# A change to a kernel

A Trainium2 kernel in raw Bass. Each change is traced through the code before it is run; then its result is given, and at the end why.

## The inputs

The reference program's inputs, by name, type and shape:

~~~text
L0_attn_x: float32 [8, 512, 256]
L0_attn_w_qkv: float32 [256, 768]
L0_attn_w_out: float32 [256, 256]
L0_attn_decay_param: float32 [16]
L0_ffn_router_w: float32 [32, 256]
L0_ffn_router_b: float32 [32]
L0_ffn_gate_w: float32 [32, 192, 256]
L0_ffn_up_w: float32 [32, 192, 256]
L0_ffn_down_w: float32 [32, 256, 192]
L0_ffn_shared_gate_w: float32 [192, 256]
L0_ffn_shared_up_w: float32 [192, 256]
L0_ffn_shared_down_w: float32 [256, 192]
~~~

## The kernel

This version passes the check below. Parts that the changes do not touch are left out, as marked.

~~~python
import concourse.bass as bass
from concourse import mybir
from contextlib import ExitStack
def moe_block(nc, x, w_qkv, w_out, decay_param, router_w, router_b, gate_w, up_w, down_w,
              shared_gate_w, shared_up_w, shared_down_w, w_late, out):
    f32, f16, i32, u32 = mybir.dt.float32, mybir.dt.float16, mybir.dt.int32, mybir.dt.uint32
    ALU = mybir.AluOpType
    ACT = mybir.ActivationFunctionType
    AX = mybir.AxisListType
    P = 128
    NB, S, H = x.shape
    T = NB * S
    NT = T // P
    TS = S // P
    HC = H // P
    HEADS = decay_param.shape[0]
    D = H // HEADS
    E, I, _ = gate_w.shape
    K = 4
    LN_EPS = 1e-5
    DEN_EPS = 1e-6
    IC = I - P
    GU = 2 * I
    GUW = HC * 2 * GU
    DNW = 4 * H
    EW = GUW + DNW
    NE = E + 1
    PREP = 3
    EARLY = PREP * NB
    ROUTED = T * K // P + E - 1
    TILES = NT + ROUTED
    ROUND = 4
    DEEP = 16
    XG = 7
    BATCH = 8
    LISTED = (ROUTED + BATCH - 1) // BATCH * BATCH
    CAP = T + P
    ROW = 2 * H + 32
    ID_AT, SHARE_AT, EXP_AT = 2 * H, 2 * H + 8, 2 * H + 16
    SCALE = 1.8
    xv = x.rearrange("b (j p) h -> b p j h", p=P)
    ctx = ExitStack()
    with ctx:
        def sb(name, shape, dt):
            return ctx.enter_context(nc.sbuf_tensor(name, shape, dt))
        def ps(name, shape, dt=f32):
            return ctx.enter_context(nc.psum_tensor(name, shape, dt))
        def sem(name):
            return ctx.enter_context(nc.semaphore(name))
        ACCS = 3
        xrow = nc.dram_tensor("xrow_scratch", [T, ROW // 2], f32, kind="Internal").ap()
        xlist = nc.dram_tensor("xlist_scratch", [E * CAP, ROW // 2], f32, kind="Internal").ap()
        acc = [nc.dram_tensor(f"acc{n}_scratch", [T + P, H], f32, kind="Internal").ap() for n in range(ACCS)]
# ... lines 54 to 57 left out
        pad_block = nc.dram_tensor("pad_scratch", [P, ROW // 2], f32, kind="Internal").ap()
# ... lines 59 to 61 left out
        W = sb("W", [P, NE * EW], f16)
        LATE = (NE - EARLY) * EW // 2
        late = W[:, EARLY * EW:NE * EW].bitcast(f32)
        ARENA = 8448
        arena = sb("arena", [P, ARENA], f32)[:, :]
        def carver(region, size):
            at = [0]
            def carve(words):
                a = at[0]
                at[0] += words
                assert at[0] <= size, (at[0], size)
                return region[:, a:at[0]]
            return carve
# ... lines 75 to 79 left out
        kphi = [carve(S) for _ in range(HC)]
        qks = [carve(S) for _ in range(HC)]
        qphi = [carve(S) for _ in range(HC)]
        ksum = [carve(S) for _ in range(HC)]
        kvsum = [carve(S) for _ in range(HC)]
        attn_words = carve(HC * S)
# ... lines 86 to 102 left out
        STAGES = 2
        PART_AT = [0, GU, 2 * GU, 2 * GU + 2 * H]
        PARTS = len(PART_AT) - 1
# ... lines 106 to 114 left out
        STAGED = PREP * (3 * H + HC * (I + IC))
# ... lines 116 to 139 left out
        before = sb("before", [P, P], f16)
# ... lines 141 to 153 left out
        LISTS = 4
# ... lines 155 to 167 left out
        head_sums = blockones.rearrange("p (h d) -> p h d", d=D)[:, :, 0]
        headsel = x1_sb[0:HEADS, 1, :]
        ones_row = x1_sb[0:1, 2, 0:P]
        rw_nat = x1_sb[0:E, 0, :]
        rb_row = x1_sb[0:1, 3, 0:E]
        psT = [ps(f"psT{n}", [P, 512]) for n in range(3)]
        psK = ps("psK", [P, S])
        psQ = ps("psQ", [P, S])
        psV = ps("psV", [P, S])
        psD = ps("psD", [P, 2, S])
        psX = [psT[0][:, 0:H].bitcast(f16), psT[1][:, 0:H].bitcast(f16)]
        psG = [psK, psQ]
        psN = [psK, psQ]
        psA = [bank[:, 0:3 * P // 2].bitcast(f16) for bank in (psV, psT[2])]
        psY = [psD[:, 0, 0:H], psD[:, 1, 0:H]]
        consts_loaded = sem("consts_loaded")
        wattn_loaded = sem("wattn_loaded")
        x_loaded = [sem(f"x_loaded{n}") for n in range(2)]
        residual_loaded = sem("residual_loaded")
        wstage_loaded = sem("wstage_loaded")
        x1_stored = sem("x1_stored")
        xrow_stored = sem("xrow_stored")
        setup_pool = sem("setup_pool")
        consts_made = sem("consts_made")
        setup_mm = sem("setup_mm")
        setup_act = sem("setup_act")
        setup_dve = sem("setup_dve")
        ln_stats = [sem(f"ln_stats{n}") for n in range(2)]
        ln_aggr = [sem(f"ln_aggr{n}") for n in range(2)]
        ln_vare = [sem(f"ln_vare{n}") for n in range(2)]
        ln_rstd = [sem(f"ln_rstd{n}") for n in range(2)]
        ln_less, ln_shift = sem("ln_less"), sem("ln_shift")
        xn_ready = sem("xn_ready")
        xn_transposed = sem("xn_transposed")
        xnT_ready = sem("xnT_ready")
        k_ready, q_ready, v_ready = sem("k_ready"), sem("q_ready"), sem("v_ready")
        k_acted, q_acted = sem("k_acted"), sem("q_acted")
        kphi_done, kv_done, ksum_done = sem("kphi_done"), sem("kv_done"), sem("ksum_done")
        qphi_done, kvsum_done = sem("qphi_done"), sem("kvsum_done")
        qks_done, qkv_done = sem("qks_done"), sem("qkv_done")
        den_ready = sem("den_ready")
        den_clipped, den_inverted = sem("den_clipped"), sem("den_inverted")
        rden_spread, rden_turned = sem("rden_spread"), sem("rden_turned")
        attn_done = sem("attn_done")
        proj_ready = sem("proj_ready")
        x1_done = sem("x1_done")
        xn2_ready = sem("xn2_ready")
        hi_done = sem("hi_done")
        split_done = sem("split_done")
        xn2_transposed = sem("xn2_transposed")
        xT2_ready = sem("xT2_ready")
        logits_ready = sem("logits_ready")
        logits_done = sem("logits_done")
        top_done = sem("top_done")
        topi_done = sem("topi_done")
        prep_transposed = sem("prep_transposed")
        prep_hi = sem("prep_hi")
        prep_lo = sem("prep_lo")
        ids_made, route_made = sem("ids_made"), sem("route_made")
        share_shifted, share_exp, share_done = sem("share_shifted"), sem("share_exp"), sem("share_done")
        exps_done, picks_made, taken_done, seen_done = sem("exps_done"), sem("picks_made"), sem("taken_done"), sem("seen_done")
        rank_ready, picks_ranked, rank_done, dest_done = sem("rank_ready"), sem("picks_ranked"), sem("rank_done"), sem("dest_done")
        pay_stored = sem("pay_stored")
        list_loaded = [sem(f"list_loaded{n}") for n in range(LISTS)]
        rows_listed = [sem(f"rows_listed{n}") for n in range(LISTS)]
        dump_stored, zeros_made, zeros_stored = sem("dump_stored"), sem("zeros_made"), sem("zeros_stored")
        chain = sem("chain")
        counts_ready, counts_kept, pads_made, pad_stored, pads_listed = sem("counts_ready"), sem("counts_kept"), sem("pads_made"), sem("pad_stored"), sem("pads_listed")
        owner_done, owner_turned, tables_done = sem("owner_done"), sem("owner_turned"), sem("tables_done")
        late_loaded = [[sem(f"late_loaded{n}_{p}") for p in range(PARTS)] for n in range(STAGES)]
        late_hi, late_lo = sem("late_hi"), sem("late_lo")
        xg_loaded = [sem(f"xg_loaded{c}") for c in range(XG)]
        y_kept = [sem(f"y_kept{c}") for c in range(ROUND)]
        y_stored = [sem(f"y_stored{c}") for c in range(ROUND)]
        x_turned, xT_done, share_picked, token_copied = sem("x_turned"), sem("xT_done"), sem("share_picked"), sem("token_copied")
        gu_ready, silu_done, a_done = sem("gu_ready"), sem("silu_done"), sem("a_done")
        a_hi_done, a_split = sem("a_hi_done"), sem("a_split")
        a_turned, aT_done = sem("a_turned"), sem("aT_done")
        y_ready, y_done = sem("y_ready"), sem("y_done")
# ... lines 247 to 249 left out
        def shared_tile(t):
            return 0 <= t < NT
        def routed_tile(t):
            return NT <= t < TILES
        def a_tile(t):
            return 0 <= t < TILES
        def listed(j):
            return rows_listed[j % LISTS], 16 * K * (j // LISTS + 1)
        LIST_FROM = [0, 0, 0] + [4 + 13 * n for n in range(NB - 2)] + [89]
        FETCHED = [(LIST_FROM[b] + 7) // K for b in range(NB + 2)]
        PADDED = [E * max(b - 1, 0) // (NB - 2) for b in range(NB + 1)]
        def y_sent(t):
            if shared_tile(t):
                return y_kept[t % ROUND], 16 * (t // ROUND + 1)
            return y_stored[t % ROUND], 16 * ((t - NT) // ROUND + 1)
        class Step:
            def __init__(self, b):
                self.b = b
                self.past, self.before, self.now, self.after = 2 <= b, 1 <= b <= NB, b < NB, b < NB - 1
        def steps(do):
            for b in range(NB + 1):
                do(Step(b))
        def wait_apart(eng, semaphore, value):
            eng.wait_ge(semaphore, value)
            nc.vector.memset(carrier[:, :], 0.0)
        SLOTS = [("prep", n) for n in range(6)] \
            + [("xn2", j) for j in range(TS)] + [("prep", n) for n in range(6, 9)]
        assert len(SLOTS) == 13
        ORDER = [("rank", 0)] + SLOTS
        def bank_at(kind, n):
            return 2 if kind == "rank" else SLOTS.index((kind, n)) % 3
        def bank_of(kind, n):
            return psT[bank_at(kind, n)]
        def evacuated(kind, n, b):
            if kind == "rank":
                return picks_ranked, b - 1
            if kind == "prep":
                return prep_lo, 9 * b + n + 1
            return xT2_ready, TS * (b - 1) + n + 1
        def there(kind, st):
            return {"rank": st.past, "prep": st.now, "xn2": st.before}[kind]
        def wait_bank(eng, kind, n, st):
            at = ORDER.index((kind, n))
            for b in range(st.b, -1, -1):
                for other in reversed(ORDER[:at] if b == st.b else ORDER):
                    if there(other[0], Step(b)) and bank_at(*other) == bank_at(kind, n):
                        eng.wait_ge(*evacuated(*other, b))
                        return
# ... lines 298 to 315 left out
        def staged(b):
            return 16 * (4 + 2 * PREP) * (b + 1) + 16 * 4
        LATE_N = NE - EARLY
        IN_LAST_PASS = STAGES * PARTS
        def late_part(t):
            k = t - 2 - (t - 2) // 4
            return divmod(IN_LAST_PASS + k, PARTS) if 2 <= t and t % 4 != 1 and IN_LAST_PASS + k < PARTS * LATE_N else None
        WS = 256.0
        @block.sync
        def _(sp):
            row_at = [[sp.alloc_register(f"row_at{half}_{n}") for n in range(BATCH)] for half in range(2)]
            row_of = [0] * TILES
            def rows_of(batch):
                sp.load(row_at[batch % 2], row_i[0:1, BATCH * batch:BATCH * (batch + 1)])
                for n, r in enumerate(row_at[batch % 2][0:ROUTED - BATCH * batch]):
                    row_of[NT + BATCH * batch + n] = sp.snap(r, min_val=0, max_val=E * CAP - P)
            def load_late(n, p):
                if n >= STAGES:
                    sp.wait_ge(late_lo, PARTS * (n - STAGES) + p + 1)
                sp.dma_start(stage[n % STAGES][p], w_late[n][:, PART_AT[p]:PART_AT[p + 1]]).then_inc(late_loaded[n % STAGES][p], 16)
# ... lines 336 to 359 left out
            def store_payload(b):
                sp.wait_ge(ids_made, b + 1)
                sp.wait_ge(share_done, b + 1)
                sp.dma_start(xrow_v[b][:, :, H:ROW // 2], payload).then_inc(pay_stored, 16)
            FIRST = XG
            def load_list(j):
                if j >= LISTS:
                    sp.wait_ge(*listed(j - LISTS))
                if j == 0:
                    sp.wait_ge(pad_stored, 16)
                sp.wait_ge(xrow_stored, 16 * (j // TS + 1))
                sp.wait_ge(pay_stored, 16 * (j // TS + 1))
                sp.dma_start(list_row[j % LISTS][:, :], xrow_tiles[j]).then_inc(list_loaded[j % LISTS], 16)
            def step(st):
                b = st.b
                if b >= 3:
                    for j in range(FETCHED[b], FETCHED[b] + 2):
                        load_list(j)
                if b == NB:
                    sp.wait_ge(prep_transposed, 9 * NB)
                    for n in range(STAGES):
                        for p in range(PARTS):
                            load_late(n, p)
                    sp.wait_ge(xn_ready, TS * NB)
                    for t in range(FIRST):
                        load_tile(t)
                if st.past:
                    store_payload(b - 2)
                if st.before:
                    sp.wait_ge(x1_done, 2 * b)
                    sp.dma_start(x1_v[b - 1], x1_sb).then_inc(x1_stored, 16)
                    sp.wait_ge(split_done, 2 * b)
                    sp.dma_start(xrow_v[b - 1][:, :, 0:H], row_words).then_inc(xrow_stored, 16)
                if st.now:
                    if not st.before:
                        sp.wait_ge(setup_mm, 1)
                    sp.dma_start(x1_sb, xv[b]).then_inc(residual_loaded, 16)
                if b == 1:
                    sp.wait_ge(pads_made, 1)
                    sp.dma_start(pad_block, pad_row).then_inc(pad_stored, 16)
                    sp.wait_ge(pad_stored, 16)
                if 1 <= b < NB - 1:
                    for e in range(PADDED[b], PADDED[b + 1]):
                        sp.dma_start(xlist_e[e, 0:P], pad_block).then_inc(pads_listed, 16)
                if b >= 2:
                    for j in range(FETCHED[b] + 2 if b >= 3 else 0, FETCHED[b + 1]):
                        load_list(j)
                if st.after:
                    sp.wait_ge(prep_transposed, 9 * b + 9)
                    load_experts(sp, b + 1)
                if b == 0:
                    for n in range(2):
                        sp.dma_start(acc[n][T:T + P], x[0, 0:P]).then_inc(dump_stored, 16)
            steps(step)
            AHEAD = XG - 1
# ... lines 415 to 434 left out
                    sp.dma_start(sums[b][n], acc_v[n][b]).then_inc(sums_loaded[b], 16)
            for b in range(NB):
                sp.wait_ge(sums_added, b + 1)
                sp.dma_start(out_v[b], sums[b][0]).then_inc(out_stored, 16)
            sp.wait_ge(out_stored, 16 * NB)
        def w_halves(e, part):
            off = 2 * part * GU if part < HC else GUW
            width = GU if part < HC else 2 * H
            return W[:, e * EW + off:e * EW + off + width], W[:, e * EW + off + width:e * EW + off + 2 * width], width
        @block.gpsimd
        def _(pool):
            nc.gpsimd.memset(ident32[:, :], 0.0).then_inc(setup_pool, 1)
            nc.gpsimd.memset(row_words, 0.0).then_inc(zeros_made, 1)
            nc.gpsimd.memset(headsel, 0.0).then_inc(setup_pool, 1)
            nc.gpsimd.memset(ones_row, 1.0).then_inc(consts_made, 1)
            nc.gpsimd.memset(mhalf[:, :], -0.5).then_inc(consts_made, 1)
            pool.wait_ge(setup_pool, 2)
            nc.gpsimd.affine_select(out=ident32[:, :], in_=ident32[:, :], compare_op=ALU.not_equal, fill=1.0,
                                    base=0, pattern=[[-1, P]], channel_multiplier=1).then_inc(consts_made, 1)
            hv = headsel.rearrange("p (h d) -> p h d", d=D)
            nc.gpsimd.affine_select(out=hv, in_=hv, compare_op=ALU.not_equal, fill=1.0,
                                    base=0, pattern=[[-1, HEADS], [0, D]], channel_multiplier=1).then_inc(consts_made, 1)
            pool.wait_ge(consts_made, 4)
            nc.gpsimd.tensor_copy(ident16[:, :], ident32[:, :]).then_inc(consts_made, 1)
            nc.gpsimd.iota(iota_i, [[1, E]], base=0, channel_multiplier=0).then_inc(setup_pool, 1)
            nc.gpsimd.iota(tiles_i[:, 0:2], [[P, 2]], base=0, channel_multiplier=1).then_inc(setup_pool, 1)
            nc.gpsimd.memset(before[:, :], 1.0).then_inc(setup_pool, 1)
            nc.gpsimd.memset(payload, 0.0).then_inc(route_made, 1)
            nc.gpsimd.memset(one16[:, :], 1.0).then_inc(route_made, 1)
            nc.gpsimd.memset(one[:, :], 1.0).then_inc(route_made, 1)
            nc.gpsimd.memset(seen[0][:, :, :], 1 / TS).then_inc(route_made, 1)
            pool.wait_ge(setup_pool, 5)
            nc.gpsimd.tensor_copy(iota_e[:, :], iota_i).then_inc(route_made, 1)
            nc.gpsimd.tensor_copy(row[:, :], tiles_i[:, 0:2]).then_inc(route_made, 1)
            nc.gpsimd.affine_select(out=before[:, :], in_=before[:, :], compare_op=ALU.is_ge, fill=0.0,
                                    base=-1, pattern=[[1, P]], channel_multiplier=-1).then_inc(route_made, 1)
            nc.gpsimd.memset(pad_row, 0.0).then_inc(setup_pool, 1)
            pool.wait_ge(setup_pool, 6)
            nc.gpsimd.iota(pad_row[:, ID_AT // 2:ID_AT // 2 + 1].bitcast(i32), [[0, 1]], base=T, channel_multiplier=1).then_inc(pads_made, 1)
            def k_sum_product(b, c):
                pool.wait_ge(qphi_done, HC * b + c + 1)
                pool.wait_ge(ksum_done, HC * b + c + 1)
                nc.gpsimd.tensor_tensor(qks[c], qphi[c], ksum[c], ALU.mult).then_inc(qks_done, 1)
            def kv_sum_product(b, c):
                pool.wait_ge(kvsum_done, HC * b + c + 1)
                nc.gpsimd.tensor_tensor(kvsum[c], qphi[c], kvsum[c], ALU.mult).then_inc(qkv_done, 1)
            def root(n, b):
                pool.wait_ge(ln_vare[n], b + 1)
                if n == 0 and b >= 1:
                    pool.wait_ge(xn_ready, TS * b)
                nc.gpsimd.tensor_tensor(rstd[n][:, :], vare[n][:, :], mhalf[:, :], ALU.pow).then_inc(ln_rstd[n], 1)
                if n == 0:
                    pool.wait_ge(ln_less, b + 1)
                    pool.wait_ge(ln_rstd[0], b + 1)
                    nc.gpsimd.tensor_tensor(shift, less, rstd[0][:, :], ALU.mult).then_inc(ln_shift, 1)
            def list_rows(a, z):
                for n in range(a, z):
                    j = n // K
                    if n % K == 0:
                        pool.wait_ge(list_loaded[j % LISTS], 16 * (j // LISTS + 1))
                        pool.wait_ge(dest_done, j // TS + 1)
                    nc.gpsimd.indirect_dma_start(xlist[:, :], bass.IndirectOffsetOnAxis(ap=dest[:, n:n + 1], axis=0),
                                                 list_row[j % LISTS][:, :], None).then_inc(rows_listed[j % LISTS], 16)
            def number_rows(b):
                if b >= 1:
                    pool.wait_ge(pay_stored, 16 * b)
                nc.gpsimd.iota(ids, [[P, TS], [0, 1]], base=P * TS * b, channel_multiplier=1).then_inc(ids_made, 1)
            def step(st):
                b = st.b
                def list_some(a, z):
                    if b >= 2:
                        list_rows(min(LIST_FROM[b] + a, LIST_FROM[b + 1]), min(LIST_FROM[b] + z, LIST_FROM[b + 1]))
                if st.past:
                    number_rows(b - 2)
                if b >= 3:
                    list_some(0, 3)
                if st.after:
                    root(0, b + 1)
                if b >= 3:
                    list_some(3, 6)
                if st.now:
                    k_sum_product(b, 0)
                if b >= 3:
                    list_some(6, 8)
                if st.before:
                    root(1, b - 1)
                if b >= 3:
                    list_some(8, 9)
                if st.before:
                    for h in range(2):
                        part = slice(2 * h, 2 * h + 2)
                        pool.wait_ge(hi_done, 2 * (b - 1) + h + 1)
                        nc.gpsimd.tensor_tensor(rows[:, part, H:2 * H], xn2[:, part], rows[:, part, 0:H], ALU.subtract).then_inc(split_done, 1)
                if st.now:
                    kv_sum_product(b, 0)
                if b >= 3:
                    list_some(9, 10)
                if st.now:
                    k_sum_product(b, 1)
                if b >= 3:
                    list_some(10, 12)
                if st.now:
                    kv_sum_product(b, 1)
                list_some(12 if b >= 3 else 0, 20)
            root(0, 0)
            steps(step)
            number_rows(NB - 1)
            list_rows(LIST_FROM[NB + 1], K * NT)
            pool.wait_ge(x1_stored, 16 * NB)
            pool.wait_ge(dump_stored, 16 * 2)
            pool.wait_ge(zeros_stored, 16 * (NB + 1))
            for t in range(NT - ROUND, NT):
                pool.wait_ge(*y_sent(t))
            for t in range(NT, TILES):
                pool.wait_ge(token_copied, t - NT + 1)
                pool.wait_ge(y_done, t + 1)
                if t - ACCS >= NT:
                    pool.wait_ge(*y_sent(t - ACCS))
                nc.gpsimd.indirect_dma_start(acc[t % ACCS][:, :], bass.IndirectOffsetOnAxis(ap=token[:, (t - NT) % DEEP:(t - NT) % DEEP + 1], axis=0),
                                             y_sb[t % ROUND], None, compute_op=ALU.add).then_inc(y_stored[t % ROUND], 16)
        @block.scalar
        def _(act):
            act.dma_start(decay_in[:, :], decay_param.rearrange("(h o) -> h o", o=1)).then_inc(consts_loaded, 16)
            act.dma_start(rb_row, router_b.rearrange("(o e) -> o e", o=1)).then_inc(consts_loaded, 16)
            act.dma_start(rw_nat, router_w).then_inc(consts_loaded, 16)
            act.dma_start(wout_sb, w_out.rearrange("(c p) n -> p c n", p=P)).then_inc(wattn_loaded, 16)
            act.wait_ge(setup_mm, 1)
            nc.scalar.activation(decay[:, :], psT[0][:, 0:HC], ACT.Exp, scale=-1.0).then_inc(setup_act, 1)
            nc.scalar.activation(blockones, psT[1][:, 0:P], ACT.Copy).then_inc(setup_act, 1)
            nc.scalar.activation(rb[:, :], psV[:, 0:E], ACT.Copy).then_inc(setup_act, 1)
            nc.scalar.activation(rwT[:, :, 0, :], psD[:, 0, 0:HC * E].rearrange("p (c e) -> p c e", c=HC), ACT.Copy).then_inc(setup_act, 1)
            def act_tile(t):
                if t == 0:
                    share_out(NB - 1)
                if a_tile(t):
                    act.wait_ge(gu_ready, t + 1)
                    if t >= 1:
                        act.wait_ge(a_done, t)
                    nc.scalar.activation(gate, psG[t % 2][:, 0:I], ACT.Silu, scale=1 / WS).then_inc(silu_done, 1)
                if a_tile(t - 1):
# ... lines 575 to 587 left out
                        act.wait_ge(share_picked, t - 2 - NT + 1)
                        nc.scalar.activation(y_sb[(t - 2) % ROUND], psY[t % 2], ACT.Copy, scale=share[:, (t - 2 - NT) % DEEP:(t - 2 - NT) % DEEP + 1]).then_inc(y_done, 1)
                    else:
                        nc.scalar.activation(y_sb[(t - 2) % ROUND], psY[t % 2], ACT.Copy, scale=1 / WS).then_inc(y_done, 1)
                if late_part(t):
                    if t == 2:
                        act.wait_ge(proj_ready, 2 * NB)
                        act.wait_ge(attn_done, HC * NB)
                    late_high(*late_part(t))
            def late_high(n, p):
                act.wait_ge(late_loaded[n % STAGES][p], 16 * (n // STAGES + 1))
                hi, _, _ = w_halves(EARLY + n, p)
                nc.scalar.activation(hi, stage[n % STAGES][p], ACT.Copy, scale=WS).then_inc(late_hi, 1)
            def share_out(b):
                act.wait_ge(share_shifted, b + 1)
                nc.scalar.activation(shares, shares, ACT.Exp).then_inc(share_exp, 1)
            def norm_in(b):
                act.wait_ge(ln_shift, b + 1)
                if b >= 1:
                    act.wait_ge(xn_transposed, HC * b)
                for j in range(TS):
                    nc.scalar.activation(xn[:, j], x_sb[b % 2][:, j], ACT.Identity, bias=shift[:, j:j + 1], scale=rstd[0][:, j:j + 1]).then_inc(xn_ready, 1)
            def xn_out(b):
                for c in range(HC):
                    act.wait_ge(xn_transposed, HC * b + c + 1)
                    nc.scalar.activation(xnT[:, c, :], psN[c][:, :], ACT.Copy).then_inc(xnT_ready, 1)
            def rows_hi(b, h):
                act.wait_ge(xn2_ready, TS * b + 2 * h + 2)
                nc.scalar.activation(rows[:, 2 * h:2 * h + 2, 0:H], xn2[:, 2 * h:2 * h + 2], ACT.Copy).then_inc(hi_done, 1)
            def prep_out(b, n):
                act.wait_ge(prep_transposed, 9 * b + n + 1)
                dst, _, width = w_halves(PREP * b + n // 3, n % 3)
                nc.scalar.activation(dst, bank_of("prep", n)[:, 0:width], ACT.Copy, scale=WS).then_inc(prep_hi, 1)
            def k_parts(b, c):
                act.wait_ge(k_ready, HC * b + c + 1)
                nc.scalar.activation(kv[c], psK[:, :], ACT.Exp)
                nc.scalar.activation(kphi[c], psK[:, :], ACT.Relu).then_inc(k_acted, 1)
            def q_parts(b, c):
                act.wait_ge(q_ready, HC * b + c + 1)
                nc.scalar.activation(qks[c], psQ[:, :], ACT.Exp)
                nc.scalar.activation(qphi[c], psQ[:, :], ACT.Relu).then_inc(q_acted, 1)
            def step(st):
                b = st.b
                if st.now:
                    k_parts(b, 0)
                if st.before:
                    act.wait_ge(den_inverted, b)
                    nc.scalar.activation(attn_words.rearrange("p (n d) -> p n d", d=D), rden[:, :].unsqueeze(2).to_broadcast([P, TS * HEADS, D]), ACT.Copy).then_inc(rden_spread, 1)
                if st.now:
                    q_parts(b, 0)
                if st.past:
                    share_out(b - 2)
                if b == NB:
                    for n in range(STAGES):
                        for p in range(PARTS):
                            late_high(n, p)
                if st.after:
                    norm_in(b + 1)
                if b + 2 < NB:
                    act.wait_ge(xn_ready, TS * (b + 1))
                    act.dma_start(x_sb[b % 2], xv[b + 2]).then_inc(x_loaded[b % 2], 16)
                if st.now:
                    k_parts(b, 1)
                    prep_out(b, 0)
                    q_parts(b, 1)
                    prep_out(b, 1)
                if st.before:
                    if b == 1:
                        act.wait_ge(zeros_stored, 16 * (NB + 1))
                    else:
                        act.wait_ge(xrow_stored, 16 * (b - 1))
                    rows_hi(b - 1, 0)
                if st.now:
                    prep_out(b, 2)
                if st.before:
                    rows_hi(b - 1, 1)
                if st.after:
                    xn_out(b + 1)
                if st.now:
                    prep_out(b, 3)
                    prep_out(b, 4)
                    prep_out(b, 5)
                if st.before:
                    for j in range(TS):
                        act.wait_ge(xn2_transposed, TS * (b - 1) + j + 1)
                        nc.scalar.activation(xT2[j % 2].rearrange("p s c t -> p (s c t)"),
                                             bank_of("xn2", j)[:, 0:H].bitcast(f16), ACT.Copy).then_inc(xT2_ready, 1)
                if st.now:
                    for n in range(6, 9):
                        prep_out(b, n)
# ... lines 678 to 683 left out
        def _(dve):
            def norm_stats(n, src, b):
                for j in range(TS):
                    nc.vector.bn_stats(stats[n][:, j], src[:, j]).then_inc(ln_stats[n], 1)
                wait_apart(dve, ln_stats[n], TS * b + TS)
                for j in range(TS):
                    nc.vector.bn_aggr(mv[n][:, j], stats[n][:, j]).then_inc(ln_aggr[n], 1)
                if n == 0 and b >= 1:
                    dve.wait_ge(ln_shift, b)
                wait_apart(dve, ln_aggr[n], TS * b + TS)
                nc.vector.tensor_scalar(vare[n][:, :], mv[n][:, :, 1], LN_EPS, None, ALU.add).then_inc(ln_vare[n], 1)
                if n == 0:
                    nc.vector.tensor_scalar(less, mv[0][:, :, 0], -1.0, None, ALU.mult).then_inc(ln_less, 1)
            dve.wait_ge(x_loaded[0], 16)
            norm_stats(0, x_sb[0], 0)
# ... lines 699 to 706 left out
            def norm(n, dst, src, b, done):
                dve.wait_ge(ln_rstd[n], b + 1)
                for j in range(TS):
                    nc.vector.tensor_scalar(dst[:, j], src[:, j], mv[n][:, j, 0:1], rstd[n][:, j:j + 1],
                                            ALU.subtract, ALU.mult).then_inc(done, 1)
            def phi(b, c):
                n = HC * b + c
                dve.wait_ge(k_acted, n + 1)
                nc.vector.scalar_tensor_tensor(kphi[c], kv[c], 1.0, kphi[c], ALU.min, ALU.add).then_inc(kphi_done, 1)
                dve.wait_ge(q_acted, n + 1)
                nc.vector.scalar_tensor_tensor(qphi[c], qks[c], 1.0, qphi[c], ALU.min, ALU.add).then_inc(qphi_done, 1)
            def k_sum(b, c):
                n = HC * b + c
                dve.wait_ge(kphi_done, n + 1)
                nc.vector.tensor_tensor_scan(ksum[c], decay[:, c:c + 1].to_broadcast([P, S]), kphi[c], 0.0, ALU.mult, ALU.add).then_inc(ksum_done, 1)
            def k_times_v(b, c):
                dve.wait_ge(v_ready, HC * b + c + 1)
                if not (isinstance(b, int) and b == 0):
                    dve.wait_ge(attn_done, HC * b)
                nc.vector.tensor_tensor(kv[c], psV[:, :], kphi[c], ALU.mult).then_inc(kv_done, 1)
            def kv_sum(b, c):
                dve.wait_ge(kv_done, HC * b + c + 1)
                nc.vector.tensor_tensor_scan(kvsum[c], decay[:, c:c + 1].to_broadcast([P, S]), kv[c], 0.0, ALU.mult, ALU.add).then_inc(kvsum_done, 1)
            def prep_out(b, n):
                dve.wait_ge(prep_hi, 9 * b + n + 1)
                hi, dst, width = w_halves(PREP * b + n // 3, n % 3)
                nc.vector.scalar_tensor_tensor(dst, bank_of("prep", n)[:, 0:width], WS, hi, ALU.mult, ALU.subtract).then_inc(prep_lo, 1)
            def step(st):
                b = st.b
# ... lines 736 to 745 left out
                if st.before:
                    for c in range(HC):
                        if c == 0:
                            dve.wait_ge(rden_turned, b)
                            dve.wait_ge(qkv_done, HC * b)
                        nc.vector.tensor_tensor(attnT[:, c, :], kvsum[c], psD[:, c, :], ALU.mult).then_inc(attn_done, 1)
                if st.past:
                    count_rows(b - 2)
                if st.now:
                    phi(b, 0)
                    k_sum(b, 0)
                    k_times_v(b, 0)
                if st.before:
                    for h in range(2):
                        if h == 0:
                            dve.wait_ge(residual_loaded, 16 * b)
                        dve.wait_ge(proj_ready, 2 * (b - 1) + h + 1)
                        nc.vector.tensor_tensor(x1_sb[:, 2 * h:2 * h + 2], psD[:, h, :].rearrange("p (j h) -> p j h", h=H),
                                                x1_sb[:, 2 * h:2 * h + 2], ALU.add).then_inc(x1_done, 1)
                    dve.wait_ge(x1_done, 2 * b)
                    norm_stats(1, x1_sb, b - 1)
                if st.past:
                    rank_picks(b - 2)
                    place(b - 2)
                if st.now:
                    for n in range(2):
                        prep_out(b, n)
                if b == NB:
                    for m in range(2):
                        late_low(*divmod(m, PARTS))
                if st.before:
                    dve.wait_ge(x1_stored, 16 * b)
                    norm(1, xn2, x1_sb, b - 1, xn2_ready)
                if st.now:
                    kv_sum(b, 0)
                    prep_out(b, 2)
                    phi(b, 1)
                    for n in range(3, 6):
                        prep_out(b, n)
                    k_sum(b, 1)
                    k_times_v(b, 1)
                    kv_sum(b, 1)
                if b == NB:
                    dve.wait_ge(split_done, 2 * NB)
                    for m in range(2, STAGES * PARTS):
                        late_low(*divmod(m, PARTS))
                if st.before:
                    dve.wait_ge(logits_ready, TS * b)
                    nc.vector.tensor_tensor(logits[:, :, :], psD[:, 0, 0:TS * E].rearrange("p (j e) -> p j e", e=E),
                                            rb[:, :].unsqueeze(1).to_broadcast([P, TS, E]), ALU.add).then_inc(logits_done, 1)
                if st.now:
                    for n in range(6, 9):
                        prep_out(b, n)
                if st.before:
                    wait_apart(dve, logits_done, b + 1)
                    for j in range(TS):
                        nc.vector.max(top8[:, j], logits[:, j]).then_inc(top_done, 1)
                    wait_apart(dve, top_done, TS * b)
                    for j in range(TS):
                        nc.vector.max_index(idx8[:, j], top8[:, j], logits[:, j]).then_inc(topi_done, 1)
            links = [0]
            def link(instruction):
                links[0] += 1
                instruction.then_inc(chain, 1)
                dve.wait_ge(chain, links[0])
            def choose(b):
                v = nc.vector
                if b >= 1:
                    dve.wait_ge(pay_stored, 16 * b)
                v.tensor_tensor(shares, top8[:, :, 0:K], top8[:, :, 0:1].to_broadcast([P, TS, K]), ALU.subtract).then_inc(share_shifted, 1)
                dve.wait_ge(topi_done, TS * (b + 1))
                v.tensor_copy(row_experts, idx8[:, :, 0:K]).then_inc(exps_done, 1)
            def count_rows(b):
                v = nc.vector
                dve.wait_ge(exps_done, b + 1)
                v.tensor_tensor(picks_v, iota_e[:, :].unsqueeze(1).unsqueeze(1).to_broadcast([P, TS, K, E]),
                                row_experts.unsqueeze(3).to_broadcast([P, TS, K, E]), ALU.is_equal).then_inc(picks_made, 1)
                dve.wait_ge(picks_made, b + 1)
                link(v.tensor_tensor(paired, picks_v[:, :, 0:2], picks_v[:, :, 2:K], ALU.add))
                v.tensor_tensor(taken[:, :, :], paired[:, :, 0], paired[:, :, 1], ALU.add).then_inc(taken_done, 1)
                dve.wait_ge(taken_done, b + 1)
                v.tensor_tensor(seen[(b + 1) % 2][:, :, :], seen[b % 2][:, :, :], taken[:, :, :], ALU.add).then_inc(seen_done, 1)
# ... lines 828 to 830 left out
            def rank_picks(b):
                v = nc.vector
                dve.wait_ge(rank_ready, b + 1)
                v.tensor_tensor(ranked_v, picks_v, bank_of("rank", 0)[:, 0:TS * E].rearrange("p (j e) -> p j e", j=TS).unsqueeze(2).to_broadcast([P, TS, K, E]),
                                ALU.mult).then_inc(picks_ranked, 1)
                dve.wait_ge(picks_ranked, b + 1)
                v.tensor_reduce(rank[:, :], ranked.rearrange("p (n e) -> p n e", e=E), AX.X, ALU.add).then_inc(rank_done, 1)
            def place(b):
                v = nc.vector
                dve.wait_ge(rank_done, b + 1)
                v.scalar_tensor_tensor(dest[:, TS * K * b:TS * K * (b + 1)].rearrange("p (j k) -> p j k", k=K), row_experts, float(CAP), rank[:, :].rearrange("p (j k) -> p j k", k=K),
                                       ALU.mult, ALU.add).then_inc(dest_done, 1)
                dve.wait_ge(share_exp, b + 1)
                link(v.tensor_reduce(share_sum[:, :], shares, AX.X, ALU.add))
                link(v.reciprocal(share_sum[:, :], share_sum[:, :]))
                v.scalar_tensor_tensor(shares, shares, SCALE / WS, share_sum[:, :].unsqueeze(2).to_broadcast([P, TS, K]),
                                       ALU.mult, ALU.mult).then_inc(share_done, 1)
            def count_tiles():
                v = nc.vector
                dve.wait_ge(counts_ready, 1)
                v.tensor_copy(counts[:, :], psD[:, 0, 0:E]).then_inc(counts_kept, 1)
                dve.wait_ge(counts_kept, 1)
                link(v.tensor_scalar(tiles_i[:, :], counts[:, :], -1.0, None, ALU.add))
                link(v.tensor_scalar(tiles_i[:, :], tiles_i[:, :], P.bit_length() - 1, None, ALU.arith_shift_right))
            def end_tiles():
                v = nc.vector
                v.scalar_tensor_tensor(at_end[:, :], iota_e[:, :], float(CAP), counts[:, :], ALU.mult, ALU.add)
                link(v.tensor_copy(tiles[:, :], tiles_i[:, :]))
                link(v.tensor_tensor_scan(tile_end[:, :], one[:, :].to_broadcast([P, E]), tiles[:, :], 0.0, ALU.mult, ALU.add))
                link(v.scalar_tensor_tensor(at_end[:, :], tile_end[:, :], -float(P), at_end[:, :], ALU.mult, ALU.add))
                link(v.tensor_tensor(step_up[:, 0:E - 1], at_end[:, 1:E], at_end[:, 0:E - 1], ALU.subtract))
            def own_tiles(n):
                v = nc.vector
                link(v.tensor_scalar(ended[n][:, :], tile_end[:, :], row[:, n:n + 1], None, ALU.is_le, ALU.add, accum_out=owner[:, n:n + 1]))
                link(v.tensor_tensor(ended[n][:, 0:E - 1], ended[n][:, 0:E - 1], step_up[:, 0:E - 1], ALU.mult))
                link(v.tensor_reduce(first[:, n:n + 1], ended[n][:, 0:E - 1], AX.X, ALU.add))
            def place_tiles():
                v = nc.vector
                link(v.scalar_tensor_tensor(first[:, :], row[:, :], float(P), first[:, :], ALU.mult, ALU.add))
                link(v.tensor_scalar(first[:, :], first[:, :], at_end[:, 0:1], None, ALU.add))
                v.scalar_tensor_tensor(first_row[:, :], owner[:, :], float(E), first[:, :], ALU.is_lt, ALU.mult).then_inc(owner_done, 1)
            def tables_out():
                v = nc.vector
                dve.wait_ge(owner_turned, 1)
                link(v.tensor_copy(owner_all[:, :], psD[:, 0, 0:LISTED]))
                v.tensor_scalar(owner_i[:, :], owner_all[0:1, :], float(E - 1), float(EW), ALU.min, ALU.mult).then_inc(tables_done, 1)
                v.tensor_copy(row_i[:, :], psD[0:1, 0, LISTED:2 * LISTED]).then_inc(tables_done, 1)
            def turn_out(t):
                dve.wait_ge(x_turned, t + 1)
                nc.vector.tensor_copy(xT[t % 2].rearrange("p s c t -> p (s c t)"), psX[t % 2]).then_inc(xT_done, 1)
            def share_pick(t):
                if routed_tile(t):
                    if t - NT >= DEEP:
                        dve.wait_ge(y_done, t - DEEP + 1)
                        dve.wait_ge(*y_sent(t - DEEP))
                    n = (t - NT) % DEEP
                    came = xg[t % XG]
                    nc.vector.tensor_copy(token[:, n:n + 1], came[:, ID_AT:ID_AT + 2].bitcast(i32)).then_inc(token_copied, 1)
                    nc.vector.scalar_tensor_tensor(matched[:, n * K:(n + 1) * K], came[:, EXP_AT:EXP_AT + 2 * K].bitcast(f32), owner_all[:, t - NT:t - NT + 1],
                                                   came[:, SHARE_AT:SHARE_AT + 2 * K].bitcast(f32), ALU.is_equal, ALU.mult,
                                                   accum_out=share[:, n:n + 1]).then_inc(share_picked, 1)
            def dve_tile(t):
# ... lines 893 to 900 left out
                if a_tile(t):
                    dve.wait_ge(silu_done, t + 1)
                    nc.vector.scalar_tensor_tensor(act32[t % 2], psG[t % 2][:, I:GU], 1 / WS, gate, ALU.mult, ALU.mult).then_inc(a_done, 1)
                if a_tile(t + 1):
                    share_pick(t + 1)
# ... lines 906 to 923 left out
            def late_low(n, p):
                dve.wait_ge(late_hi, PARTS * n + p + 1)
                hi, lo, _ = w_halves(EARLY + n, p)
                nc.vector.scalar_tensor_tensor(lo, stage[n % STAGES][p], WS, hi, ALU.mult, ALU.subtract).then_inc(late_lo, 1)
            dve.wait_ge(route_made, 7)
            steps(step)
# ... lines 930 to 937 left out
        def _(pe):
# ... lines 939 to 947 left out
            def xn_in(b):
                pe.wait_ge(xn_ready, TS * b + TS)
                for c in range(HC):
                    if b >= 1:
                        pe.wait_ge((k_acted, q_acted)[c], HC * b)
                    for j in range(TS):
                        last = nc.tensor.transpose(psN[c][:, j * P:(j + 1) * P], xn[:, j, c * P:(c + 1) * P], ident32[:, :])
                    last.then_inc(xn_transposed, 1)
# ... lines 956 to 983 left out
            def count():
                pe.wait_ge(seen_done, NB)
                pe.wait_ge(logits_done, NB + 1)
                for j in range(TS):
                    last = nc.tensor.matmul(psD[:, 0, 0:E], ones16, seen[NB % 2][:, j, :], start=(j == 0), stop=(j == TS - 1))
                last.then_inc(counts_ready, 1)
            def turn_owners():
                pe.wait_ge(owner_done, 1)
                for n in range(2):
                    width = min(P, LISTED - n * P)
                    nc.tensor.matmul(psD[:, 0, n * P:n * P + width], owner[:, n:n + 1].to_broadcast([P, P]), ident32[:, 0:width], start=True, stop=True)
                    last = nc.tensor.transpose(psD[0:1, 0, LISTED + n * P:LISTED + (n + 1) * P], first_row[:, n:n + 1], ident32[:, :])
                last.then_inc(owner_turned, 1)
            def turn_in(t):
                pe.wait_ge(xg_loaded[t % XG], 16 * (t // XG + 1))
                for n in range(2 * HC):
                    last = nc.tensor.transpose(psX[t % 2][:, n * P:(n + 1) * P], xg[t % XG][:, n * P:(n + 1) * P], ident16[:, :])
                last.then_inc(x_turned, 1)
            expert_at = [[pe.alloc_register(f"expert_at{half}_{n}") for n in range(BATCH)] for half in range(2)]
            at_of = [0] * TILES
            def experts_of(batch):
                pe.load(expert_at[batch % 2], owner_i[0:1, BATCH * batch:BATCH * (batch + 1)])
                for n, r in enumerate(expert_at[batch % 2][0:ROUTED - BATCH * batch]):
                    at_of[NT + BATCH * batch + n] = pe.snap(r, min_val=0, max_val=(E - 1) * EW)
            def weights(t, off, width, height=P):
                if shared_tile(t):
                    return W[0:height, off:off + width]
                return W[0:height, bass.ds(at_of[t] + (EW + off), width)]
# ... lines 1012 to 1060 left out
            def hold_clock(n, bank=psV[:, :]):
                for _ in range(n):
                    nc.tensor.matmul(bank, ident16[:, :], W[:, 0:S], start=True, stop=True)
            def project(dst, st, c, which, acted, ready):
                n = HC * st.b + c
                if not (isinstance(n, int) and n == 0):
                    pe.wait_ge(acted, n)
                for h in range(HC):
                    last = nc.tensor.matmul(dst[:, :], wqkv_sb[:, h, which * H + c * P:which * H + (c + 1) * P], xnT[:, h, :],
                                            start=(h == 0), stop=(h == HC - 1))
                last.then_inc(ready, 1)
            def step(st):
# ... lines 1073 to 1080 left out
                if st.before:
                    den(b)
                if st.now:
                    project(psQ, st, 0, 0, q_acted, q_ready)
                if b == NB:
                    hold_clock(8)
                if st.before:
# ... lines 1088 to 1091 left out
                    last.then_inc(rden_turned, 1)
                if st.now:
                    project(psV, st, 0, 2, kv_done, v_ready)
                if b == NB:
# ... lines 1096 to 1104 left out
                if st.past:
                    rank_rows(b - 2)
                if st.now:
                    project(psK, st, 1, 1, k_acted, k_ready)
                    prep_in(st, 0)
# ... lines 1110 to 1113 left out
                if st.after:
                    xn_in(b + 1)
                if st.now:
                    for n in range(3, 6):
                        prep_in(st, n)
                if b == NB:
                    hold_clock(34)
                elif st.after:
                    pe.wait_ge(xnT_ready, HC * (b + 1) + HC)
                    project(psK, Step(b + 1), 0, 1, k_acted, k_ready)
                else:
                    pe.wait_ge(x1_done, 2 * b)
                    hold_clock(8, psD[:, 1, :])
                if st.before:
                    for j in range(TS):
                        if j % 2 == 0:
                            pe.wait_ge(split_done, 2 * (b - 1) + j // 2 + 1)
                        wait_bank(pe, "xn2", j, st)
                        bank = bank_of("xn2", j)[:, 0:H].bitcast(f16)
                        for s in range(2):
                            for c in range(HC):
                                last = nc.tensor.transpose(bank[:, (s * HC + c) * P:(s * HC + c + 1) * P],
                                                           rows[:, j, s * H + c * P:s * H + (c + 1) * P], ident16[:, :])
                        last.then_inc(xn2_transposed, 1)
                        if j >= 1:
                            route(b, j - 1)
                    route(b, TS - 1)
                if st.now:
                    for n in range(6, 9):
                        prep_in(st, n)
            def route(b, j):
                pe.wait_ge(xT2_ready, TS * (b - 1) + j + 1)
                if j == 0:
                    pe.wait_ge(x1_done, 2 * b)
                n = 0
                for sx, sw in ((0, 0), (0, 1), (1, 0)):
                    for c in range(HC):
                        last = nc.tensor.matmul(psD[:, 0, j * E:(j + 1) * E], xT2[j % 2][:, sx, c, :], rwT[:, c, sw, :],
                                                start=(n == 0), stop=(n == 3 * HC - 1))
                        n += 1
                last.then_inc(logits_ready, 1)
            def den(b):
                pe.wait_ge(qks_done, HC * b)
                pe.wait_ge(logits_done, b)
                for c in range(HC):
                    for j in range(TS):
                        n = j * HEADS + c * P // D
                        last = nc.tensor.matmul(psD[:, 0, n:n + P // D], qks[c][:, j * P:(j + 1) * P], head_sums, start=True, stop=True)
                last.then_inc(den_ready, 1)
            xn_in(0)
            pe.wait_ge(setup_dve, 3)
            pe.wait_ge(wattn_loaded, 32)
            pe.wait_ge(route_made, 7)
            steps(step)
            for t in range(TILES + 2):
                pe_tile(t)
_INS = ['L0_attn_x', 'L0_attn_w_qkv', 'L0_attn_w_out', 'L0_attn_decay_param', 'L0_ffn_router_w', 'L0_ffn_router_b',
        'L0_ffn_gate_w', 'L0_ffn_up_w', 'L0_ffn_down_w', 'L0_ffn_shared_gate_w', 'L0_ffn_shared_up_w', 'L0_ffn_shared_down_w']
_OUTS = [((8, 512, 256), 'float32')]
def laid_out(gate, up, down):
    import numpy as _np
    n, i, h = gate.shape
    gu = _np.concatenate([gate, up], axis=1).reshape(n, 2 * i, h // 128, 128).transpose(0, 3, 2, 1).reshape(n, 128, -1)
    turned = down.transpose(0, 2, 1)
    return _np.concatenate([gu, turned[:, :128], _np.concatenate([turned[:, 128:], turned[:, 128:]], axis=1)], axis=2)
def kernel(**inputs):
    import numpy as _np
    import concourse.bacc as _bacc
    from concourse import mybir as _mybir
    from concourse.bass_utils import run_bass_kernel_spmd as _run
    given = {name: _np.asarray(inputs[name]) for name in _INS}
    given['w_late'] = laid_out(*[given[f'L0_ffn_{n}_w'][23:] for n in ('gate', 'up', 'down')])
    nc = _bacc.Bacc("TRN2", target_bir_lowering=False, num_devices=1)
    arrays, args = {}, []
    for name in _INS + ['w_late']:
        a = _np.ascontiguousarray(given[name])
        arrays[f"in_{name}_dram"] = a
        args.append(nc.dram_tensor(f"in_{name}_dram", a.shape, _mybir.dt.from_np(a.dtype), kind="ExternalInput").ap())
    for i, (shape, dtype) in enumerate(_OUTS):
        dt = _mybir.dt.from_np(_np.dtype(dtype))
        args.append(nc.dram_tensor(f"out_{i}_dram", shape, dt, kind="ExternalOutput").ap())
    moe_block(nc, *args)
# ... lines 1196 to 1199 left out
~~~

## The check

Each version is built for the chip and then run in the instruction-level simulator with its race detector on. The run must end, and the outputs must be finite and agree with the reference within bounds. A version can fail by a data race, a semaphore race, a deadlock, NaN or inf, wrong values, a read of memory that it has not written, or a refusal by the build. The simulator fills memory that was never written with NaN and refuses most reads of bytes that still belong to an earlier tile.

## Change 1, to the kernel above

~~~diff
--- before.py
+++ after.py
@@ -204,7 +204,7 @@
         k_acted, q_acted = sem("k_acted"), sem("q_acted")
         kphi_done, kv_done, ksum_done = sem("kphi_done"), sem("kv_done"), sem("ksum_done")
         qphi_done, kvsum_done = sem("qphi_done"), sem("kvsum_done")
-        qks_done, qkv_done = sem("qks_done"), sem("qkv_done")
+        qks_done, qks_made, qkv_done = sem("qks_done"), sem("qks_made"), sem("qkv_done")
         den_ready = sem("den_ready")
         den_clipped, den_inverted = sem("den_clipped"), sem("den_inverted")
         rden_spread, rden_turned = sem("rden_spread"), sem("rden_turned")
@@ -471,10 +471,10 @@
             nc.gpsimd.memset(pad_row, 0.0).then_inc(setup_pool, 1)
             pool.wait_ge(setup_pool, 6)
             nc.gpsimd.iota(pad_row[:, ID_AT // 2:ID_AT // 2 + 1].bitcast(i32), [[0, 1]], base=T, channel_multiplier=1).then_inc(pads_made, 1)
-            def k_sum_product(b, c):
-                pool.wait_ge(qphi_done, HC * b + c + 1)
-                pool.wait_ge(ksum_done, HC * b + c + 1)
-                nc.gpsimd.tensor_tensor(qks[c], qphi[c], ksum[c], ALU.mult).then_inc(qks_done, 1)
+            def k_sum_product(b):
+                pool.wait_ge(qphi_done, HC * b + 1)
+                pool.wait_ge(ksum_done, HC * b + 1)
+                nc.gpsimd.tensor_tensor(qks[0], qphi[0], ksum[0], ALU.mult).then_inc(qks_done, 1)
             def kv_sum_product(b, c):
                 pool.wait_ge(kvsum_done, HC * b + c + 1)
                 nc.gpsimd.tensor_tensor(kvsum[c], qphi[c], kvsum[c], ALU.mult).then_inc(qkv_done, 1)
@@ -513,7 +513,7 @@
                 if b >= 3:
                     list_some(3, 6)
                 if st.now:
-                    k_sum_product(b, 0)
+                    k_sum_product(b)
                 if b >= 3:
                     list_some(6, 8)
                 if st.before:
@@ -528,11 +528,7 @@
                 if st.now:
                     kv_sum_product(b, 0)
                 if b >= 3:
-                    list_some(9, 10)
-                if st.now:
-                    k_sum_product(b, 1)
-                if b >= 3:
-                    list_some(10, 12)
+                    list_some(9, 12)
                 if st.now:
                     kv_sum_product(b, 1)
                 list_some(12 if b >= 3 else 0, 20)
@@ -783,6 +779,8 @@
                     for n in range(3, 6):
                         prep_out(b, n)
                     k_sum(b, 1)
+                    dve.wait_ge(ksum_done, HC * b + HC)
+                    nc.vector.tensor_tensor(qks[1], qphi[1], ksum[1], ALU.mult).then_inc(qks_made, 1)
                     k_times_v(b, 1)
                     kv_sum(b, 1)
                 if b == NB:
@@ -1153,7 +1151,8 @@
                         n += 1
                 last.then_inc(logits_ready, 1)
             def den(b):
-                pe.wait_ge(qks_done, HC * b)
+                pe.wait_ge(qks_done, b)
+                pe.wait_ge(qks_made, b)
                 pe.wait_ge(logits_done, b)
                 for c in range(HC):
                     for j in range(TS):
~~~

### Trace

1. The diff, in order.
   - It adds a semaphore `qks_made`.
   - Pool's `k_sum_product(b)` now does chunk 0 only: reads `qphi[0]`, `ksum[0]`, writes `qks[0]`, increments `qks_done`.
   - Pool's step loses `k_sum_product(b, 1)`, which stood between `kv_sum_product(b, 0)` and `kv_sum_product(b, 1)`. `list_some(9, 10)` and `list_some(10, 12)` merge.
   - The DVE step gains a wait `ksum_done >= HC*b + HC` and a product into `qks[1]`, incrementing `qks_made`.
   - PE's `den(b)` now waits `qks_done >= b` and `qks_made >= b`.

2. Counts, with H = 256 and NB = 8, so HC = 2. Batch 0 raises `qks_done` to 1 and `qks_made` to 1, and `den(1)` asks for 1 and 1. Batch 3 gives 4 and 4 for `den(4)`; batch 7 gives 8 and 8 for `den(8)`. Each semaphore has one incrementing engine, and the printed waits match. The merged listing covers rows 9 to 11 in the same order, so `rows_listed` keeps its totals.

3. Are the new DVE operands written when read? `phi(b, 1)` writes `qphi[1]`, and `k_sum(b, 1)` writes `ksum[1]` with `ksum_done`. The added wait, 2b + 2, is reached only when that scan is done. There is no `qphi_done` wait, but three `prep_out` instructions and the completed scan stand between the `qphi[1]` writer and this reader. The Trainium skill's VectorE page calls the queue strict FIFO, and says that a semaphore or one intervening DVE op removes the stale read. The kernel's `end_tiles` leans on the same thing: `at_end` is written without an increment and read after later links. This closes.

4. Is the output safe? ACT's Exp writes `qks[1]`, and `phi(b, 1)` waits `q_acted` before reading it. The new product overwrites `qks[1]` after that read, on the same engine. PE reads it in `den(b+1)` after `qks_made >= b+1`. The next Exp into `qks[1]` needs a `q_ready` from a projection issued on PE after `den(b+1)`; matmuls complete in program order by the Trainium skill's TensorE page. All operands are f32 SBUF tensors of full partition height, legal for a DVE `tensor_tensor`. `k_times_v` follows and touches `kv[1]`, `psV` and `kphi[1]`, not these buffers. This closes as well.

5. Is a deadlock introduced? The DVE product waits only on its own preceding scan. Pool has one wait pair fewer. `den(b+1)` waits on DVE and Pool work of step b, and DVE reaches that work before its step b+1 wait on `rden_turned`. No cycle is visible.

6. What did the removed Pool instruction carry besides `qks[1]`? The old Pool order in step b was `k_sum_product(b, 0)`, `kv_sum_product(b, 0)`, `k_sum_product(b, 1)`, `kv_sum_product(b, 1)`. Old `den(b+1)` waited `qks_done >= 2b + 2`, met by the third of these. Its completion followed, on the FIFO Pool queue, that of `kv_sum_product(b, 0)`, which reads `qphi[0]` and `kvsum[0]`. So `den` was also ordered after that read of `qphi[0]`. The new wait `qks_done >= b+1` is met by the first instruction alone and says nothing about the second.

7. Who next writes `qphi[0]`? ACT does, in `q_parts(b+1, 0)`: `nc.scalar.activation(qphi[c], psQ[:, :], ACT.Relu)`. Its printed wait is `q_ready >= HC*(b+1) + 1`. That comes from `project(psQ, st, 0, 0, q_acted, q_ready)`, issued on PE right after `den(b+1)`. The projection itself waits `q_acted >= 2(b+1)`, an ACT count. Thus the old chain ran: Pool's read of `qphi[0]`, `k_sum_product(b, 1)`, `qks_done`, `den`, projection, `q_ready`, Relu. The middle link is now gone.

8. Does another chain put `kv_sum_product(b, 0)` before that Relu? Take b = 0, Relu in step 1.
   - `qkv_done` is waited on by DVE at the `attnT` multiply: `dve.wait_ge(qkv_done, HC * b)`. That stands after `rden_turned`. ACT's earlier wait is `den_inverted`, which must come before `rden_spread` and so before `rden_turned`; it does not follow the `attnT` wait.
   - `attn_done` is raised later still by that multiply, and is no printed wait of ACT's `q_parts` or PE's chunk-0 Q projection.
   - `qks_made` is raised by DVE after `kv_sum(b, 0)` has produced Pool's input. It shows the input exists, not that Pool has consumed it.
   - `split_done` and `ln_rstd[1]` of step b are issued on Pool before `kv_sum_product(b, 0)`. `ln_shift` for batch b+2 is issued after it, in step b+1, but ACT's `norm_in(b+2)` comes after `q_parts(b+1, 0)`.
   - `logits_done` before `den(b+1)` leads back to `split_done` of step b, again earlier on Pool.
   - `k_parts(b+1, 0)` rests on `k_ready`, from a projection behind `xnT_ready`, whose Pool ancestor is `root(0, b+1)`, earlier in step b.

   The left-out parts of PE's and DVE's `step` might hold a further wait; nothing printed supplies one.

9. Can the overlap really happen? Pool may be late with its read in `kv_sum_product(b, 0)`. Meanwhile DVE finishes `qks[1]`, `qks_done` already stands at b+1 from chunk 0, and PE runs `den(b+1)` and the Q projection, neither of which waits for that read. ACT then writes `qphi[0]` for batch b+1 with the read for batch b outstanding. Even when timing is kind, the two SBUF accesses have no ordering between them.

10. The same question for other buffers. `qphi[1]` is read by `kv_sum_product(b, 1)`; its overwrite follows the chunk-1 projection in left-out lines, so it is not decided here. `ksum[0]` is rewritten on DVE after `rden_turned`, which follows `den` and its `qks_done` wait: ordered. `kvsum[0]` is rewritten after the `qkv_done` wait: ordered.

11. Weighing: counts, operands and the new DVE read hold. The fault met first is ACT's Relu into `qphi[0]` against Pool's `kv_sum_product(b, 0)` read, from batch 1 on, since the dropped product was the only printed link between them. The forecast is a data race, with the left-out step lines as the remaining doubt.

Verdict before the run: it fails with a data race (chance of passing: 10 in 100).

### Result

The version failed with a data race.

~~~text
RaceCondition: Single-core race (core 0)
WRITE(W) without proper synchronization with prior op READ(W) which is Pool instruction #31, but this WRITE is only synchronized with Pool instructions through #30.
Prior Instruction I-2093 :  PL TensorTensor wait:S[kvsum_done]>=1 out=[dt.float32@W_set+38912:[[42240, 128], [1, 512]]] in=[dt.float32@W_set+36864:[[42240, 128], [1, 512]], dt.float32@W_set+38912:[[42240, 128], [1, 512]]] op=AluOpType.mult  update:S[qkv_done]++1
Current Instruction I-3719 : ACT Activation out=[dt.float32@W_set+36864:[[42240, 128], [1, 512]]] in=[dt.float32@psQ_set:[[512, 128], [1, 512]], 0, 1, 0] func=ActivationFunctionType.Relu  update:S[q_acted]++1
~~~

## Trying a fix

Steps 6 to 9 found this fault: I-2093, Pool #31, is `kv_sum_product(0, 0)` reading `qphi[0]`; I-3719 is ACT's next `Relu`; synchronization stops at #30. `den` must cover #31 by waiting on `qkv_done`, which also restores the order for later PE, ACT and DVE work.

~~~diff
--- before.py
+++ after.py
@@ -1154,4 +1154,5 @@
                 pe.wait_ge(qks_done, b)
                 pe.wait_ge(qks_made, b)
+                pe.wait_ge(qkv_done, HC * (b - 1) + 1)
                 pe.wait_ge(logits_done, b)
                 for c in range(HC):
~~~

In `den(1)` the wait asks for 1, the increment of I-2093; in `den(8)` it asks for 15 of 16. The Q projection and `Relu` follow it. The removed chunk-1 product stood behind this same Pool instruction, so no new cycle should arise, and later `qkv_done` increments follow the counted one on Pool. What remains is the DVE read of `qphi[1]`, covered by the later scan's completion, and the left-out lines. Chance of passing: 90 in 100.

The patched version passed the check.

The pass confirms that waiting in `den` closes the race. The patched version was not run on a chip. The patch cures the fault and leaves the chunk-1 product on DVE. It gives up the chance for `den` and the chunk-0 Q projection to pass Pool's read, though neither touches `qphi[0]`. A wait in ACT's `q_parts`, before the Relu, is the narrower place. `qks_done >= b` is now implied by Pool's order.

## Why change 1 failed

The rule comes from the message and the Trainium skill's architecture page: engines are ordered only by semaphores, and unsynchronised access to the same memory is a real hazard. Before the change, the increment of the chunk-1 product protected the earlier Pool read, and PE's wait carried that order on to ACT. A chip could thus overwrite `qphi[0]` during a late Pool read; not run.

The trace in hindsight. The forecast was right. Steps 6 to 8 decided it: the lost order over the `qphi[0]` read, then a search for another chain. The message settles that no left-out line orders that pair.

Step 3 is false in "The Trainium skill's VectorE page calls the queue strict FIFO". The skill says so on its TensorE and PSUM pages; the VectorE page supplies the intervening-op remark. The conclusion there does not depend on this.

Step 10 left `qphi[1]` open because of left-out lines. The message does not settle it. For the overwrites in steps 1 to 6, printed lines order it: ACT's `norm_in(b + 1)` stands before `q_parts(b, 1)` and waits for the `ln_shift` that Pool raises in step b, after `kv_sum_product(b - 1, 1)`. Step 7 has no `norm_in`; there the order rests on left-out lines, and the patched version passed with no wait added for that chunk.

To carry over. When an instruction that raises a semaphore moves to another engine, list the earlier instructions on the old engine whose reads and writes its increment also covered, and check that each later conflicting access to those buffers is still ordered after them, directly or through a chain of waits.
